# A change to a kernel

A Trainium2 kernel in raw Bass. Each change is traced through the code before it is run; then its result is given, and at the end why.

## The inputs

From the reference program:

~~~python
kernel_name = 'mk_metaformer_d1_conv_nhwc128_321da1'
~~~

The reference program's inputs, by name, type and shape:

~~~text
x: float32 [16, 128, 128, 128]
L0_conv_wq: float32 [128, 128]
L0_conv_bq: float32 [128]
L0_conv_wk: float32 [128, 128]
L0_conv_bk: float32 [128]
L0_conv_wv: float32 [128, 128]
L0_conv_bv: float32 [128]
L0_conv_wo: float32 [128, 128]
L0_conv_bo: float32 [128]
L0_conv_gamma: float32 [128]
L0_conv_beta: float32 [128]
L0_ffn_gate_w: float32 [64, 128]
L0_ffn_gate_b: float32 [64]
L0_ffn_weight1: float32 [64, 129, 512]
L0_ffn_weight2: float32 [64, 513, 128]
~~~

## The kernel

This version passes the check below. Parts that the changes do not touch are left out, as marked.

~~~python
from contextlib import ExitStack
import concourse.bass as bass
from concourse import mybir
F32 = mybir.dt.float32
U32 = mybir.dt.uint32
ALU = mybir.AluOpType
ACT = mybir.ActivationFunctionType
AX = mybir.AxisListType.X
P = 128
W = 128
TI = 4
NI = P // TI
IC = 4
NK = NI // IC
TC = TI * IC
CW = TC * W
IW = TI * W
XR = 4
NO = 3
HEADS = 8
E = 64
K = 8
EPS_C, EPS_O, EPS_T = 1e-6, 1e-5, 1e-5
SI = 8
NS = NI // SI
SW = SI * TI // 2 * P
HID = 512
HC = HID // P
L_LOAD, L_BNA, L_STA, L_U, L_TRU, L_UT, L_GRAM = 0, 6, 10, 11, 17, 18, 19
S_MUT, S_G, S_A1, S_ATT, S_WP, S_MT = 49, 51, 52, 53, 55, 56
L_MY, L_BNO, L_N, L_GB = 57, 58, 59, 60
L_BNZ, L_STZ, L_STORE = 67, 71, 66
# ... lines 33 to 44 stand in the diff
    with ExitStack() as ctx:
        def sb(name, shape, dt=F32):
            return ctx.enter_context(nc.sbuf_tensor(name, shape, dt))
        def bank(name):
            return ctx.enter_context(nc.psum_tensor(name, [P, 512], F32))
        def sem(name):
            return ctx.enter_context(nc.semaphore(name))
        U = sb("U", [P, 2, NK, CW])
        xa = sb("xa", [P, XR, CW])
        UT = sb("UT", [P, 2, IW])
        zT = sb("zT", [P, 2, IW])
        Ls = sb("Ls", [P, 2, TI * E])
        LTS = sb("LTS", [P, 2, SW])
        ident = sb("ident", [P, P])
# ... lines 59 to 78 left out
        stO = sb("stO", [P, 2, TI, 3])
# ... lines 80 to 82 left out
        CD = sb("CD", [P, 2, 2 * NS * K + NS])
        CI = sb("CI", [P, 2, NS * K], U32)
        NM = sb("NM", [P, 2, NS])
        ci = sb("ci", [P, 2, NS * K], U32)
        soff = sb("soff", [P, NS * K])
        XV = sb("XV", [P, 2, NS * K]); XT = sb("XT", [P, 2, NS * K]); XS = sb("XS", [P, 2, NS])
        tv = sb("tv", [P, K]); tp = sb("tp", [P, K], U32); tpf = sb("tpf", [P, K]); ng = sb("ng", [P, 1])
        pos = sb("pos", [P, 2 * NS * K])
        hot = sb("hot", [P, K, 2 * NS * K])
        tok8 = sb("tok8", [P, K]); e8 = sb("e8", [P, K]); eL = sb("eL", [P, 2, NS])
        sm = sb("sm", [P, 2 + 2 * NS])
# ... lines 94 to 108 stand in the diff
                return v.rearrange("p (a b) -> p a b", a=dims[0])
# ... lines 110 to 138 stand in the diff
        O = [bank(f"O{i}") for i in range(NO)]
        L, MB = LM[:, 0:TI * E], LM[:, TI * E:512]
        s_const = sem("s_const"); s_iota = sem("s_iota"); s_setup = sem("s_setup"); s_wtp = sem("s_wtp"); s_wtc = sem("s_wtc")
        s_x = [sem(f"s_x{i}") for i in range(XR)]
        s_acc = [sem(f"s_acc{i}") for i in range(2 * NK)]
        s_store = [sem(f"s_store{i}") for i in range(2 * NK)]
        s_setup_dve = sem("s_setup_dve")
        names = ("a_bn a_var a_ln a_rstd a_mu u_ready tru ut_ready gram mut muts g g_copied a1 a1s att att_s "
                 "nmx pexp prs p_ready wp wps mt mt_ready my o_bn o_var o_ln o_r o_rs n_done pool_g gb "
# ... lines 148 to 158 stand in the diff
            return c if it is None else it * 2 + c
        def cnt(b, per, extra):
            c, it = b
            base = c * per + extra
            return base if it is None else it * (2 * per) + base
        def item(b, t, lag, per=1):
            c, it = b
            off, i = divmod(t - lag, NI)
# ... lines 167 to 172 stand in the diff
        def dma_uses(b, extra=0):
            c, it = b
            base = 16 * (c // 2 + 1 + extra)
            return base if it is None else it * 16 + base
        def bodies(eng, body):
            for c in range(LOOP0):
                body((c, None))
            with eng.Fori(0, LOOPS) as it:
                body((LOOP0, it))
                body((LOOP0 + 1, it))
            for c in range(NB, LAST):
# ... lines 184 to 186 left out
        def utile(b, i, j):
            o = (i % IC) * IW + j * W
            return U[:, b[0] % 2, i // IC, o:o + W]
# ... lines 190 to 194 left out
        def _(sp):
# ... lines 196 to 204 left out
            def body(b):
                for t in range(NI):
                    if r := item(b, t, L_LOAD, IC):
                        a, k = r
                        wait(sp, S["u_ready"], cnt(a, NK, k - XR + 1))
                        bv = val(a)
                        sp.dma_start(xa[:, k % XR:k % XR + 1, :],
                                     x_v[:, bass.ds(bv, 1), k * CW:(k + 1) * CW]).then_inc(s_x[k % XR], 16)
                    if r := item(b, t, L_STORE, IC):
                        a, k = r
                        n = a[0] % 2 * NK + k
                        wait(sp, s_acc[n], dma_uses(a))
                        bv = val(a)
# ... lines 218 to 223 stand in the diff
            sp.dma_start(b1s, w1[:, W, :]).then_inc(s_bias, 16)
            sp.dma_start(b2s, w2[:, HID, :]).then_inc(s_bias, 16)
            def weights(e, n, s, first):
                if not first:
                    sp.wait_ge(R_["o"], n - WR + 1)
                sp.dma_start(wring[:, s:s + 1, 0:HID], w1v[0:W, bass.ds(e, 1), :]).then_inc(s_w[s], 16)
                sp.dma_start(wring[:, s, HID:2 * HID].rearrange("p (a c o) -> p a c o", a=1, c=HC),
                             w2v[:, bass.ds(e, 1), :, :]).then_inc(s_w[s], 16)
            for s in range(WR):
                weights(s, s, s, True)
# ... lines 234 to 241 stand in the diff
            gp.memset(ident[:, :], 0.0).then_inc(s_iota, 1)
            gp.memset(mask[:, :], 0.0).then_inc(s_iota, 1)
            gp.memset(pick[:, :, :], 0.0).then_inc(s_iota, 1)
            pool.wait_ge(s_iota, 3)
            gp.affine_select(out=ident[:, :], in_=ident[:, :], compare_op=ALU.not_equal, fill=1.0, base=0,
                             pattern=[[-1, P]], channel_multiplier=1).then_inc(s_iota, 1)
            hd = P // HEADS
            mv = mask[:, :].rearrange("p (h d) -> p h d", d=hd)
            gp.affine_select(out=mv, in_=mv, compare_op=ALU.is_ge, fill=-1e30, base=0,
                             pattern=[[-hd, HEADS], [0, hd]], channel_multiplier=1).then_inc(s_iota, 1)
            for g in range(2):
                pv = pick[:, g, :].rearrange("p (r e) -> p r e", r=2)
                gp.affine_select(out=pv, in_=pv, compare_op=ALU.not_equal, fill=1.0, base=-g * E,
                                 pattern=[[0, 2], [-1, E]], channel_multiplier=1).then_inc(s_iota, 1)
            pool.wait_ge(s_iota, 7)
            gp.affine_select(out=mv, in_=mv, compare_op=ALU.is_ge, fill=-1e30, base=hd - 1,
                             pattern=[[hd, HEADS], [0, hd]], channel_multiplier=-1).then_inc(s_iota, 1)
            for g in range(2):
                pool.wait_ge(s_iota, 8 + g)
                gp.iota(soff[g * E:(g + 1) * E, :].rearrange("p (s k) -> p s k", k=K),
                        pattern=[[2 * SI * TI // 2, NS], [0, K]], base=g, channel_multiplier=0,
                        allow_small_or_imprecise_dtypes=True).then_inc(s_iota, 1)
            pool.wait_ge(s_iota, 10)
            gp.iota(pos[:, :], pattern=[[1, 2 * NS * K]], base=0, channel_multiplier=0,
                    allow_small_or_imprecise_dtypes=True).then_inc(s_iota, 1)
# ... lines 267 to 272 stand in the diff
                        a, k = r
                        pool.wait_ge(S["a_rstd"], cnt(a, NK, k + 1))
                        wait(pool, S["trz"], cnt(a, NI, IC * k + IC - 2 * NI))
                        wait(pool, s_store[a[0] % 2 * NK + k], dma_uses(a, -1))
                        gp.tensor_tensor(chunk(a, k).rearrange("p (h w) -> p h w", w=W),
                                         xa[:, k % XR, :].rearrange("p (h w) -> p h w", w=W),
                                         rA[:, k % 2, :].unsqueeze(2).to_broadcast([P, TC, W]),
                                         ALU.mult).then_inc(S["u_ready"], 1)
                    if r := item(b, t, L_GB):
                        a, i = r
                        if i % 2 == 1:
                            p = i // 2
                            pool.wait_ge(S["n_done"], cnt(a, NI, i + 1))
                            o = p % 2 * 2 * IW
                            v = chunk(a, i // IC)[:, o:o + 2 * IW].rearrange("p (h w) -> p h w", w=W)
                            gp.tensor_tensor(v, v, gam_b, ALU.mult).then_inc(S["pool_g"], 1)
                            pool.wait_ge(S["pool_g"], cnt(a, NI // 2, p + 1))
                            gp.tensor_tensor(v, v, bet_b, ALU.add).then_inc(S["gb"], 1)
                            if p % 2 == 1:
                                k = i // IC
                                pool.wait_ge(S["gb"], cnt(a, NI // 2, p + 1))
                                bv = val(a)
# ... lines 295 to 331 stand in the diff
        def _(act):
            sc = nc.scalar
            sc.preload_act_table_set("natural_log_exp_and_others")
            def body(b):
                for t in range(NI):
                    if r := item(b, t, L_UT):
                        a, i = r
                        act.wait_ge(S["tru"], cnt(a, NI, i + 1))
                        wait(act, S["gram"], cnt(a, NI, i - 1))
                        sc.activation(UT[:, i % 2, :], T0[:, :], ACT.Copy).then_inc(S["ut_ready"], 1)
                    if r := item(b, t, L_ZT):
                        a, i = r
# ... lines 344 to 356 stand in the diff
                        sc.activation(sO[:, i % 2, :], vO[:, i % 2, :], ACT.Ln).then_inc(S["o_ln"], 1)
                        act.wait_ge(S["o_ln"], cnt(a, NI, i + 1))
                        sc.activation(rO[:, i % 2, :], sO[:, i % 2, :], ACT.Exp, scale=-0.5).then_inc(S["o_r"], 1)
                    if r := item(b, t, L_LTE):
                        a, i = r
                        act.wait_ge(S["tr2"], cnt(a, NI, i + 1))
                        s = i // SI
                        if i % SI == 0:
                            wait(act, S["seg_exp"], cnt(a, NS, s - 1))
# ... lines 366 to 371 stand in the diff
                        sc.activation(sA[:, :], vA[:, :], ACT.Ln).then_inc(S["a_ln"], 1)
                        act.wait_ge(S["a_ln"], cnt(a, NK, k + 1))
                        sc.activation(rA[:, k % 2, :], sA[:, :], ACT.Exp, scale=-0.5).then_inc(S["a_rstd"], 1)
                    if r := item(b, t, L_STZ, IC):
                        a, k = r
                        act.wait_ge(S["z_var"], cnt(a, NK, k + 1))
                        sc.activation(sZ[:, :], vZ[:, :], ACT.Ln).then_inc(S["z_ln"], 1)
                        act.wait_ge(S["z_ln"], cnt(a, NK, k + 1))
                        sc.activation(rZ[:, k % 2, :], sZ[:, :], ACT.Exp, scale=-0.5).then_inc(S["z_r"], 1)
                    if r := item(b, t, L_EXP, SI):
                        a, s = r
                        act.wait_ge(S["seg_nm"], cnt(a, NS, s + 1))
                        sc.activation(LTS[:, s % 2, :], LTS[:, s % 2, :], ACT.Exp, bias=NM[:, a[0] % 2, s:s + 1],
                                      accum_out=CD[:, a[0] % 2, 2 * NS * K + s:2 * NS * K + s + 1]).then_inc(S["seg_exp"], 1)
                    if (r := item(b, t, S_ATT, NI)):
                        a, _ = r
                        act.wait_ge(S["nmx"], cnt(a, 1, 1))
                        sc.activation(At[:, :], At[:, :], ACT.Exp, bias=mx[:, 0:1],
                                      accum_out=mx[:, 1:2]).then_inc(S["pexp"], 1)
                    if (r := item(b, t, S_TEXP, NI)):
                        a, _ = r
# ... lines 393 to 421 stand in the diff
            pe.wait_ge(s_iota, 7)
            pe.wait_ge(s_const, NCONST)
            for n, i in enumerate((0, 1, 3)):
                last = te.transpose(T0[:, n * P:(n + 1) * P], nat[:, i, :], ident[:, :])
            last.then_inc(s_wtp, 1)
            pe.wait_ge(s_setup, 1)
            te.transpose(L[:, 0:E], gwn[:, 1, :], ident[0:E, 0:E]).then_inc(s_wtp, 1)
            pe.wait_ge(s_wtc, 2)
            def product(a, i):
                if i == 0:
                    pe.wait_ge(S["mt_ready"], cnt(a, 1, 1))
                wait(pe, S["n_done"], cnt(a, NI, i - NO + 1 if i >= NO else i - 1))
# ... lines 434 to 436 left out
            def body(b):
                for t in range(NI):
                    if (r := item(b, t, L_MY)) and r[1] >= 2:
                        product(*r)
                    if r := item(b, t, L_GRAM):
# ... lines 442 to 445 left out
                        for j in range(TI):
                            v = UT[:, i % 2, j * W:(j + 1) * W]
                            last = te.matmul(G[:, 0:P], v, v, start=(i == 0 and j == 0), stop=False)
# ... lines 449 to 496 left out
                    if r := item(b, t, L_TR2):
# ... lines 498 to 500 left out
                        for j in range(TI // 2):
                            last = te.transpose(LT[:, j * P:(j + 1) * P], Ls[:, i % 2, j * P:(j + 1) * P], ident[:, :])
                        last.then_inc(S["tr2"], 1)
                    if r := item(b, t, L_LOG):
# ... lines 505 to 511 left out
                        for j in range(TI):
                            last = te.matmul(L[:, j * E:(j + 1) * E], zT[:, i % 2, j * W:(j + 1) * W], gwT[:, :],
                                             start=True, stop=True)
                        last.then_inc(S["lg"], 1)
                    if r := item(b, t, L_TRZ):
                        a, i = r
                        if i % IC == 0:
                            pe.wait_ge(s_acc[a[0] % 2 * NK + i // IC], dma_uses(a))
                        wait(pe, S["zt_ready"], cnt(a, NI, i))
                        for j in range(TI):
                            last = te.transpose(T1[:, j * W:(j + 1) * W], utile(a, i, j), ident[:, :])
# ... lines 523 to 575 stand in the diff
            dve.wait_ge(s_const, NCONST)
            chain = [0]
            def link(ins):
# ... lines 579 to 581 left out
            link(ve.tensor_scalar(hbk[:, :], bqk[:, 1, :], float(HW), None, ALU.mult))
            link(ve.tensor_reduce(gws[:, 0:1], gwn[:, 0, :], AX, ALU.add))
            link(ve.tensor_scalar(gws[:, 1:2], gws[:, 0:1], 1.0 / W, None, ALU.mult))
            ve.tensor_scalar(gwn[:, 1, :], gwn[:, 0, :], gws[:, 1:2], None, ALU.subtract).then_inc(s_setup, 1)
            dve.wait_ge(s_wtp, 1)
            ve.tensor_copy(wT[:, :, :], T0[:, 0:3 * P].rearrange("p (n f) -> p n f", n=3)).then_inc(s_wtc, 1)
# ... lines 588 to 590 left out
            def body(b):
                for t in range(NI):
# ... lines 593 to 596 left out
                    if r := item(b, t, L_BNO):
                        a, i = r
                        dve.wait_ge(S["my"], cnt(a, NI, i + 1))
                        for n in range(TI // 2):
                            last = ve.bn_stats(stO[:, i % 2, 2 * n:2 * n + 2, :].rearrange("p n s -> p (n s)"), pair(O[i % NO], n))
# ... lines 602 to 612 left out
                    if (r := item(b, t, S_TOP, NI)):
# ... lines 614 to 631 left out
                        M = 2 * NS * K
# ... lines 633 to 670 left out
                    if r := item(b, t, L_BNA):
                        a, i = r
                        k = i // IC
                        if i % IC == 0:
                            c, it = a
                            base = 16 * (2 * c + k // XR + 1)
                            dve.wait_ge(s_x[k % XR], base if it is None else it * 64 + base)
                            wait(dve, S["a_mu"], cnt(a, NK, k - 1))
                        for n in range(TI // 2):
                            j = i % IC * TI + 2 * n
                            last = ve.bn_stats(stA[:, k % 2, j:j + 2, :].rearrange("p n s -> p (n s)"), pair(xa[:, k % XR, :], j // 2))
                        last.then_inc(S["a_bn"], 1)
                    if r := item(b, t, L_STA, IC):
                        a, k = r
# ... lines 685 to 690 stand in the diff
                        if i % IC == 0:
                            dve.wait_ge(s_acc[a[0] % 2 * NK + k], dma_uses(a))
                        for n in range(TI // 2):
                            j = i % IC * TI + 2 * n
                            last = ve.bn_stats(stZ[:, k % 2, j:j + 2, :].rearrange("p n s -> p (n s)"), pair(chunk(a, k), j // 2))
                        last.then_inc(S["z_bn"], 1)
                    if r := item(b, t, L_STZ, IC):
# ... lines 698 to 707 stand in the diff
                        dve.wait_ge(S["lt_done"], cnt(a, NI, SI * s + SI))
                        if s == 0:
                            wait(dve, S["cross"], cnt(a, 1, -1))
                        dve.sem_inc(S["tick"], 1)
                        ve.max(CD[:, q, s * K:(s + 1) * K], LTS[:, s % 2, :]).then_inc(S["seg_v"], 1)
                    if (r := item(b, t, L_MAXI, SI)):
# ... lines 714 to 716 left out
                        dve.sem_inc(S["tick"], 1)
                        ve.max_index(CI[:, q, s * K:(s + 1) * K], CD[:, q, s * K:(s + 1) * K], LTS[:, s % 2, :]).then_inc(S["seg_i"], 1)
                        ve.tensor_scalar(NM[:, q, s:s + 1], CD[:, q, s * K:s * K + 1], -1.0, None, ALU.mult).then_inc(S["seg_nm"], 1)
# ... lines 720 to 730 left out
                    if (r := item(b, t, S_TOP + 1, NI)):
                        a, _ = r
                        M = 2 * NS * K
                        dve.wait_ge(S["t1"], cnt(a, 4, 4))
                        xt = XT[:, :, :].rearrange("p g n -> p (g n)").unsqueeze(1).to_broadcast([P, K, M])
# ... lines 736 to 738 left out
                    if (r := item(b, t, S_FIN, NI)):
                        a, _ = r
                        dve.wait_ge(S["texp"], cnt(a, 1, 1))
                        ve.tensor_tensor(sm[:, 2:2 + 2 * NS], eL[:, :, :].rearrange("p g n -> p (g n)"),
                                         XS[:, :, :].rearrange("p g n -> p (g n)"), ALU.mult).then_inc(S["t2"], 1)
                        dve.wait_ge(S["t2"], cnt(a, 5, 3))
                        ve.tensor_reduce(sm[:, 0:1], sm[:, 2:2 + 2 * NS], AX, ALU.add).then_inc(S["t2"], 1)
# ... lines 746 to 748 left out
                        bv = val(a)
                        for g in range(2):
                            h = slice(g * E, (g + 1) * E)
# ... lines 752 to 824 stand in the diff
    import numpy as np
    import concourse.bacc as bacc
    from concourse.bass_utils import run_bass_kernel_spmd as run
# ... lines 828 to 838 left out
~~~

## The check

Each version is built for the chip and then run in the instruction-level simulator with its race detector on. The run must end, and the outputs must be finite and agree with the reference within bounds. A version can fail by a data race, a semaphore race, a deadlock, NaN or inf, wrong values, a read of memory that it has not written, or a refusal by the build. The simulator fills memory that was never written with NaN and refuses most reads of bytes that still belong to an earlier tile. The race detector takes semaphore waits and drains, with what follows from them, as order. Queue order serves between TensorE's matmuls and transposes, except in the row-tile case below; on another engine it does not order a compute instruction's write after an earlier compute instruction's read, whatever the distance. It also counts as data races, when nothing orders them, two engines on one PSUM bank and 32-partition quadrant, reads included; two matmuls from different row tiles of one tiling mode into one bank and quadrant; and two Pool instructions in which different Q7 cores both read or both write the same 16 partitions, the cores being counted from each operand's start partition. A wait on an engine's compute instruction covers its earlier compute instructions. Most reads of SBUF or PSUM bytes last written under another tensor's name are refused, padding included.

## Change 1, to the kernel above

~~~diff
--- before.py
+++ after.py
@@ -33,12 +33,14 @@
 L_TRZ, L_ZT, L_LOG, L_SC, L_TR2, L_LTE = 70, 71, 72, 73, 73, 74
 L_MAX, L_MAXI, L_EXP = 82, 86, 87
 S_CAND, S_CROSS, S_TOP, S_TEXP, S_FIN = 111, 112, 112, 114, 115
+S_GATH, S_POOL, STEP = 68, 70, 1
 def program(nc, x, wq, bq, wk, bk, wv, wo, gamma, beta, gate_w, gate_b, w1, w2, out):
     NB = x.shape[0]
     HW = x.shape[2] * x.shape[3]
     SCALE = float(HW) ** -0.5
     LOOP0, LOOPS = 4, (NB - 4) // 2
-    LAST = NB + (S_FIN + NI - 1) // NI
+    LAST = NB + 3
+    assert LAST * NI > S_FIN + (NB - 1) * NI and LAST * NI > NB * NI + S_POOL + STEP * (NB - 1)
     x_v = x.rearrange("b c h w -> c b (h w)")
     out_v = out.rearrange("b c h w -> c b (h w)")
     rows_v = out.rearrange("b c h w -> (b c h) w")
@@ -94,15 +96,15 @@
         top8 = sb("top8", [P, K])
         TV = sb("TV", [P, NB * 4])
         TK = sb("TK", [P, NB * 4])
-        TKG = sb("TKG", [P, NB * 4], U32)
-        room = U[:, :, :, :].rearrange("p a k n -> p (a k n)")
-        used = [0]
-        def place(*dims, dt=F32, parts=P):
+        halves = [U[:, h, :, :].rearrange("p k n -> p (k n)") for h in range(2)]
+        used = [0, 0]
+        def place(h, *dims, dt=F32, parts=P):
             n = 1
             for d in dims:
                 n *= d
-            v = room[0:parts, used[0]:used[0] + n]
-            used[0] += n
+            assert used[h] + n <= NK * CW, (h, used)
+            v = halves[h][0:parts, used[h]:used[h] + n]
+            used[h] += n
             if dt is not F32:
                 v = v.bitcast(dt)
             if len(dims) == 2:
@@ -110,29 +112,29 @@
             if len(dims) == 3:
                 return v.rearrange("p (a b c) -> p a b c", a=dims[0], b=dims[1])
             return v
-        Q = place(NB, 4 * P, parts=E)
-        before = place(4, 4 * P)
-        EQ = place(2, 4, 4 * P)
-        D = place(2, 4 * P)
-        R = place(2, 4, W)
-        RC = place(2, 4, W)
-        fold = place(E)
-        FV = place(2, 4, E)
-        FW = place(2, 4, E)
-        allone = place(P)
-        tvb = place(2, 4); tkb = place(2, 4); wvb = place(2, 4); nfirst = place(2, 4)
-        idx = place(2, 4, dt=U32); idxs = place(NB * 4, dt=U32); idxq = place(2, 4, dt=U32)
-        boff = place(NB, 4); tkg_f = place(NB * 4)
-        stR = place(2, 4, 3); vR = place(2, 4); sR = place(2, 4); rR = place(2, 4)
-        junk = place(4 * P)
-        sel = place(E, NB, parts=E)
-        b1s = place(HID, parts=E); b2s = place(W, parts=E)
-        PT = place(E, NB)
-        HT = place(2, HC * NB)
-        OT = place(NB, E)
-        OB = place(2, E); OE = place(2, W, parts=E); QB = place(2, 4 * P, parts=E); C = place(2, 4 * P)
+        EQ = place(0, NB, 4, P)
+        D = place(0, 2, 4, P)
+        first = place(0, 2, 4, P)
+        before = place(0, P)
+        fold = place(0, E)
+        FW = place(0, 2, 4, E)
+        allone = place(0, P)
+        wvb = place(0, 2, 4); nfirst = place(0, 2, 4)
+        idx = place(0, NB, 4, dt=U32)
+        idxs = place(0, NB, 4, dt=U32)
+        rowf = place(0, NB, 4); boff = place(0, NB)
+        stR = place(0, 2, 4, 3); vR = place(0, 2, 4); sR = place(0, 2, 4); rR = place(0, 2, 4)
+        PT = place(0, E, NB)
+        b1s = place(1, HID, parts=E); b2s = place(1, W, parts=E)
+        b1T = place(1, HC, E); b2T = place(1, E)
+        HB = place(1, 2, HC * NB); HT = place(1, 2, HC * NB)
+        OT = place(1, NB, 2, E)
+        V = place(1, 2, 4, W)
+        CS = 4
+        C = place(1, CS, 4, W)
         WR = 8
-        wring = xa[:, :, :].rearrange("p a (b n) -> p (a b) n", n=2 * HID)
+        wring = place(1, WR, 2 * HID)
+        R = xa[:, :, :].rearrange("p a (b j w) -> p (a b) j w", j=4, w=W)
         w1v = w1.rearrange("e d h -> d e h")
         w2v = w2[:, 0:HID, :].rearrange("e (c p) o -> p e c o", p=P)
         T0, T1, G, LM, LT = (bank(n) for n in ("T0", "T1", "G", "LM", "LT"))
@@ -148,11 +150,11 @@
                  "z_bn z_var z_ln z_r trz zt_ready lg l_scaled tr2 lt_done seg_v seg_i seg_nm seg_exp "
                  "tick c1 cand cross crossed t1 t2 texp fin").split()
         S = {n: sem("s_" + n) for n in names}
-        s_tail = sem("s_tail"); s_prep = sem("s_prep"); s_bias = sem("s_bias"); s_tkg = sem("s_tkg")
-        s_rows = [sem("s_rows0"), sem("s_rows1")]; s_sc = [sem("s_sc0"), sem("s_sc1")]
+        s_tail = sem("s_tail"); s_prep = sem("s_prep"); s_bias = sem("s_bias")
+        s_rows = [sem(f"s_rows{i}") for i in range(2)]; s_sc = [sem(f"s_sc{i}") for i in range(CS)]
         s_w = [sem(f"s_w{i}") for i in range(WR)]
-        tnames = ("cols idx diag row eq eqn fv qmm q_done cn cnf idxs rbn rvar rln rr cen wv fw pmm p_done "
-                  "h ht o ot ob obt oe qb cmm c tick_pe tick_pool").split()
+        tnames = ("rowf idx diag row eq fst nf idxs rbn rvar rln rr wv cen fw pmm p_done "
+                  "bt btc h hb ht o ot xt v cmm c").split()
         R_ = {n: sem("r_" + n) for n in tnames}
         def val(b):
             c, it = b
@@ -167,6 +169,10 @@
             if it is None and not 0 <= c + off < NB:
                 return None
             return ((c + off, it), i // per) if i % per == 0 else None
+        def late(b, t, start):
+            c, it = b
+            n, rest = divmod((c - NB) * NI + t - start, STEP)
+            return n if it is None and rest == 0 and 0 <= n < NB else None
         def wait(eng, s, value):
             if not (isinstance(value, int) and value <= 0):
                 eng.wait_ge(s, value)
@@ -218,6 +224,7 @@
                         sp.dma_start(out_v[:, bass.ds(bv, 1), k * CW:(k + 1) * CW],
                                      U[:, a[0] % 2, k:k + 1, :]).then_inc(s_store[n], 16)
             bodies(sp, body)
+            sp.wait_ge(S["trz"], NB * NI)
             for n in range(2 * NK):
                 sp.wait_ge(s_store[n], 16 * (NB // 2))
             sp.sem_inc(s_tail, 1)
@@ -234,8 +241,8 @@
             with sp.Fori(1, E // WR) as g:
                 for s in range(WR):
                     weights(g * WR + s, g * WR + s, s, False)
-            for q in range(2):
-                sp.wait_ge(s_sc[q], 64 * (NB // 2))
+            for q in range(CS):
+                sp.wait_ge(s_sc[q], 64 * (NB // CS))
         @block.gpsimd
         def _(pool):
             gp = nc.gpsimd
@@ -267,6 +274,21 @@
             pool.wait_ge(s_const, NCONST)
             gam_b = gam[:, :].unsqueeze(1).to_broadcast([P, 2 * TI, W])
             bet_b = bet[:, :].unsqueeze(1).to_broadcast([P, 2 * TI, W])
+            def gather(n):
+                if n == 0:
+                    pool.wait_ge(s_tail, 1)
+                    gp.memset(before, 1.0).then_inc(s_prep, 1)
+                    gp.memset(allone, 1.0).then_inc(s_prep, 1)
+                    gp.iota(boff, pattern=[[HW, NB]], base=0, channel_multiplier=0,
+                            allow_small_or_imprecise_dtypes=True).then_inc(s_prep, 1)
+                    pool.wait_ge(s_prep, 3)
+                    gp.affine_select(out=before, in_=before, compare_op=ALU.is_gt, fill=0.0,
+                                     base=0, pattern=[[-1, P]], channel_multiplier=1).then_inc(s_prep, 1)
+                pool.wait_ge(R_["idx"], n + 1)
+                for j in range(4):
+                    gp.indirect_dma_start(out=R[:, n, j, :], out_offset=None, in_=rows_v,
+                                          in_offset=bass.IndirectOffsetOnAxis(ap=idx[:, n, j:j + 1], axis=0),
+                                          ).then_inc(s_rows[n % 2], 16)
             def body(b):
                 for t in range(NI):
                     if r := item(b, t, L_U, IC):
@@ -295,37 +317,20 @@
                                 gp.dma_start(U[:, a[0] % 2, k:k + 1, :],
                                              x_v[:, bass.ds(bv, 1), k * CW:(k + 1) * CW],
                                              accum_op=ALU.add).then_inc(s_acc[a[0] % 2 * NK + k], 16)
+                    if (n := late(b, t, S_GATH)) is not None:
+                        gather(n)
             bodies(pool, body)
-            pool.wait_ge(s_tail, 1)
-            gp.memset(before, 1.0).then_inc(s_prep, 1)
-            gp.memset(sel, 0.0).then_inc(s_prep, 1)
-            gp.memset(allone, 1.0).then_inc(s_prep, 1)
-            pool.wait_ge(s_prep, 3)
-            gp.iota(boff, pattern=[[HW // W * P // P * W, NB], [0, 4]], base=0, channel_multiplier=0,
-                    allow_small_or_imprecise_dtypes=True).then_inc(s_prep, 1)
-            gp.affine_select(out=sel, in_=sel, compare_op=ALU.not_equal, fill=1.0, base=0,
-                             pattern=[[-1, E], [0, NB]], channel_multiplier=1).then_inc(s_prep, 1)
-            for j in range(4):
-                gp.affine_select(out=before[:, j, :], in_=before[:, j, :], compare_op=ALU.is_gt, fill=0.0,
-                                 base=P * j, pattern=[[-1, 4 * P]], channel_multiplier=1).then_inc(s_prep, 1)
-            with pool.Fori(0, NB // 2) as g:
-                for q in range(2):
-                    n = g * 2 + q
-                    pool.wait_ge(R_["idx"], n + 1)
-                    pool.sem_inc(R_["tick_pool"], 1)
-                    for j in range(4):
-                        gp.indirect_dma_start(out=R[:, q, j, :], out_offset=None, in_=rows_v,
-                                              in_offset=bass.IndirectOffsetOnAxis(ap=idx[:, q, j:j + 1], axis=0),
-                                              ).then_inc(s_rows[q], 16)
-            with pool.Fori(0, NB // 2) as g:
-                for q in range(2):
-                    n = g * 2 + q
-                    pool.wait_ge(R_["c"], n + 1)
-                    pool.sem_inc(R_["tick_pool"], 1)
-                    for j in range(4):
+            for g in range(0, NB, CS):
+                for j in range(4):
+                    for n in range(g, g + CS):
+                        q = n % CS
+                        if j == 0:
+                            pool.wait_ge(R_["c"], n + 1)
+                        else:
+                            pool.wait_ge(s_sc[q], (n // CS) * 64 + j * 16)
                         gp.indirect_dma_start(out=rows_v,
-                                              out_offset=bass.IndirectOffsetOnAxis(ap=idxq[:, q, j:j + 1], axis=0),
-                                              in_=C[:, q, j * P:(j + 1) * P], in_offset=None,
+                                              out_offset=bass.IndirectOffsetOnAxis(ap=idxs[:, n, j:j + 1], axis=0),
+                                              in_=C[:, q, j, :], in_offset=None,
                                               bounds_check=NB * P * P - 1, oob_is_err=False,
                                               compute_op=ALU.add).then_inc(s_sc[q], 16)
         @block.scalar
@@ -344,13 +349,6 @@
                         act.wait_ge(S["trz"], cnt(a, NI, i + 1))
                         wait(act, S["lg"], cnt(a, NI, i - 1))
                         sc.activation(zT[:, i % 2, :], T1[:, :], ACT.Copy).then_inc(S["zt_ready"], 1)
-                    if r := item(b, t, L_N):
-                        a, i = r
-                        act.wait_ge(S["o_rs"], cnt(a, NI, i + 1))
-                        for j in range(TI):
-                            last = sc.activation(utile(a, i, j), O[i % NO][:, j * W:(j + 1) * W], ACT.Identity,
-                                                 scale=rO[:, i % 2, j:j + 1], bias=mO[:, i % 2, j:j + 1])
-                        last.then_inc(S["n_done"], 1)
                     if r := item(b, t, L_BNO):
                         a, i = r
                         act.wait_ge(S["o_var"], cnt(a, NI, i + 1))
@@ -366,6 +364,13 @@
                         o = i % SI * TI * E
                         sc.activation(LTS[:, s % 2, o:o + TI * E], LT[:, 0:TI * E], ACT.Identity,
                                       bias=gb2[:, 0:1]).then_inc(S["lt_done"], 1)
+                    if r := item(b, t, L_N):
+                        a, i = r
+                        act.wait_ge(S["o_rs"], cnt(a, NI, i + 1))
+                        for j in range(TI):
+                            last = sc.activation(utile(a, i, j), O[i % NO][:, j * W:(j + 1) * W], ACT.Identity,
+                                                 scale=rO[:, i % 2, j:j + 1], bias=mO[:, i % 2, j:j + 1])
+                        last.then_inc(S["n_done"], 1)
                     if r := item(b, t, L_STA, IC):
                         a, k = r
                         act.wait_ge(S["a_var"], cnt(a, NK, k + 1))
@@ -393,29 +398,24 @@
                         act.wait_ge(S["t1"], cnt(a, 4, 4))
                         sc.activation(e8[:, :], tv[:, :], ACT.Exp, bias=ng[:, 0:1])
                         sc.activation(eL[:, :, :], XV[:, :, 0:NS * K:K], ACT.Exp, bias=ng[:, 0:1]).then_inc(S["texp"], 1)
+                    if (n := late(b, t, S_POOL)) is not None:
+                        act.wait_ge(R_["rvar"], n + 1)
+                        sc.activation(sR[:, n % 2, :], vR[:, n % 2, :], ACT.Ln).then_inc(R_["rln"], 1)
+                        act.wait_ge(R_["rln"], n + 1)
+                        sc.activation(rR[:, n % 2, :], sR[:, n % 2, :], ACT.Exp, scale=-0.5).then_inc(R_["rr"], 1)
+                    if (n := late(b, t, S_POOL + 1)) is not None:
+                        act.wait_ge(R_["pmm"], n + 1)
+                        sc.activation(PT[:, :, n:n + 1], O[n % 2][:, 0:E].unsqueeze(2), ACT.Copy).then_inc(R_["p_done"], 1)
             bodies(act, body)
-            with act.Fori(0, NB // 2) as g:
-                for q in range(2):
-                    n = g * 2 + q
-                    act.wait_ge(R_["rvar"], n + 1)
-                    sc.activation(sR[:, q, :], vR[:, q, :], ACT.Ln).then_inc(R_["rln"], 1)
-                    act.wait_ge(R_["rln"], n + 1)
-                    sc.activation(rR[:, q, :], sR[:, q, :], ACT.Exp, scale=-0.5).then_inc(R_["rr"], 1)
-                    act.wait_ge(R_["qmm"], n + 1)
-                    sc.activation(Q[:, bass.ds(n, 1), :], O[q][0:E, :].unsqueeze(1), ACT.Copy).then_inc(R_["q_done"], 1)
-                    act.wait_ge(R_["pmm"], n + 1)
-                    sc.activation(PT[:, :, bass.ds(n, 1)], (L, LT)[q][:, 0:E].unsqueeze(2), ACT.Copy).then_inc(R_["p_done"], 1)
             with act.Fori(0, E // 2) as g:
                 for q in range(2):
                     n = g * 2 + q
-                    act.wait_ge(R_["h"], n + 1)
-                    sc.activation(HT[:, q, :], (G, O[2])[q][:, 0:HC * NB], ACT.Gelu).then_inc(R_["ht"], 1)
-            with act.Fori(0, NB // 2) as g:
-                for q in range(2):
-                    n = g * 2 + q
-                    act.wait_ge(R_["cmm"], n + 1)
-                    act.wait_ge(R_["qb"], n + 1)
-                    sc.activation(C[:, q, :], O[q][:, :], ACT.Copy).then_inc(R_["c"], 1)
+                    act.wait_ge(R_["hb"], n + 1)
+                    sc.activation(HT[:, q, :], HB[:, q, :], ACT.Gelu).then_inc(R_["ht"], 1)
+            for n in range(NB):
+                act.wait_ge(R_["cmm"], n + 1)
+                wait(act, s_sc[n % CS], n // CS * 64)
+                sc.activation(C[:, n % CS, :, :].rearrange("p j w -> p (j w)"), O[n % 2][:, :], ACT.Copy).then_inc(R_["c"], 1)
         @block.tensor
         def _(pe):
             te = nc.tensor
@@ -523,53 +523,58 @@
                         last.then_inc(S["trz"], 1)
                     if (r := item(b, t, L_MY)) and r[1] < 2:
                         product(*r)
+                    if (n := late(b, t, S_POOL)) is not None:
+                        pe.wait_ge(R_["diag"], n + 1)
+                        te.matmul(O[2][:, :], allone, D[:, n % 2, :, :].rearrange("p j w -> p (j w)"),
+                                  start=True, stop=True).then_inc(R_["row"], 1)
+                    if (n := late(b, t, S_POOL + 1)) is not None:
+                        pe.wait_ge(R_["fw"], n + 1)
+                        wait(pe, R_["p_done"], n - 1)
+                        for j in range(4):
+                            last = te.matmul(O[n % 2][:, 0:E], R[:, n, j, :], FW[:, n % 2, j, :], start=(j == 0), stop=(j == 3))
+                        last.then_inc(R_["pmm"], 1)
             bodies(pe, body)
-            pe.wait_ge(s_prep, 9)
             pe.wait_ge(s_bias, 32)
-            with pe.Fori(0, NB // 2) as g:
-                for q in range(2):
-                    n = g * 2 + q
-                    pe.wait_ge(R_["diag"], n + 1)
-                    te.matmul((T0, T1)[q][:, :], allone, D[:, q, :], start=True, stop=True).then_inc(R_["row"], 1)
-                    pe.wait_ge(R_["fv"], n + 1)
-                    for j in range(4):
-                        last = te.matmul(O[q][0:E, :], FV[:, q, j, :], EQ[:, q, j, :], start=(j == 0), stop=(j == 3))
-                    last.then_inc(R_["qmm"], 1)
-                    pe.wait_ge(R_["fw"], n + 1)
-                    for j in range(4):
-                        last = te.matmul((L, LT)[q][:, 0:E], RC[:, q, j, :], FW[:, q, j, :], start=(j == 0), stop=(j == 3))
-                    last.then_inc(R_["pmm"], 1)
+            for c in range(HC):
+                te.transpose(G[:, c * E:(c + 1) * E], b1s[:, c * P:(c + 1) * P], ident[0:E, 0:E])
+            te.transpose(G[:, HC * E:(HC + 1) * E], b2s, ident[0:E, 0:E]).then_inc(R_["bt"], 1)
+            pe.wait_ge(R_["btc"], 1)
             pe.wait_ge(R_["p_done"], NB)
-            def experts(g):
+            def hidden(n, s, uses):
+                pe.wait_ge(s_w[s], uses)
+                for c in range(HC):
+                    last = te.matmul((G, O[2])[s % 2][:, c * NB:(c + 1) * NB], wring[:, s, c * P:(c + 1) * P],
+                                     PT[:, bass.ds(n, 1), :], start=True, stop=True)
+                last.then_inc(R_["h"], 1)
+            def output(n, s):
+                pe.wait_ge(R_["ht"], n + 1)
+                wait(pe, R_["ot"], n - 1)
+                for c in range(HC):
+                    last = te.matmul((T0, T1)[s % 2][:, 0:NB], wring[:, s, HID + c * P:HID + (c + 1) * P],
+                                     HT[:, s % 2, c * NB:(c + 1) * NB], start=(c == 0), stop=(c == HC - 1))
+                last.then_inc(R_["o"], 1)
+            hidden(0, 0, 32)
+            for s in range(1, WR):
+                hidden(s, s, 32)
+                output(s - 1, s - 1)
+            with pe.Fori(1, E // WR) as g:
                 for s in range(WR):
-                    q = s % 2
-                    n = g * WR + s
-                    pe.wait_ge(s_w[s], g * 32 + 32)
-                    for c in range(HC):
-                        h = (G, O[2])[q][:, c * NB:(c + 1) * NB]
-                        te.matmul(h, wring[:, s, c * P:(c + 1) * P], PT[:, bass.ds(n, 1), :], start=True, stop=False)
-                        last = te.matmul(h, b1s[:, c * P:(c + 1) * P], sel[:, bass.ds(n, 1), :], start=False, stop=True)
-                    last.then_inc(R_["h"], 1)
-                    pe.wait_ge(R_["ht"], n + 1)
-                    wait(pe, R_["ot"], n - 1)
-                    for c in range(HC):
-                        te.matmul((T0, T1)[q][:, 0:NB], wring[:, s, HID + c * P:HID + (c + 1) * P],
-                                  HT[:, q, c * NB:(c + 1) * NB], start=(c == 0), stop=False)
-                    te.matmul((T0, T1)[q][:, 0:NB], b2s, sel[:, bass.ds(n, 1), :], start=False, stop=True).then_inc(R_["o"], 1)
-            experts(0)
-            with pe.Fori(1, E // WR) as g:
-                experts(g)
-            with pe.Fori(0, NB // 2) as g:
-                for q in range(2):
-                    n = g * 2 + q
-                    pe.wait_ge(R_["ob"], n + 1)
-                    pe.sem_inc(R_["tick_pe"], 1)
-                    te.transpose((T0, T1)[q][0:E, 0:P], OB[:, q, :], ident[:, :]).then_inc(R_["obt"], 1)
-                    pe.wait_ge(R_["qb"], n + 1)
-                    for j in range(4):
-                        last = te.matmul(O[q][:, j * P:(j + 1) * P], QB[:, q, j * P:(j + 1) * P], OE[:, q, :],
-                                         start=True, stop=True)
-                    last.then_inc(R_["cmm"], 1)
+                    hidden(g * WR + s, s, g * 32 + 32)
+                    output(g * WR + s - 1, (s - 1) % WR)
+            output(E - 1, WR - 1)
+            pe.wait_ge(R_["ot"], E)
+            def turn(n):
+                te.transpose((T0, T1)[n % 2][:, 0:P], OT[:, n, :, :].rearrange("p g e -> p (g e)"), ident[:, :]).then_inc(R_["xt"], 1)
+            turn(0)
+            for n in range(NB):
+                if n + 1 < NB:
+                    wait(pe, R_["v"], n)
+                    turn(n + 1)
+                pe.wait_ge(R_["v"], n + 1)
+                wait(pe, R_["c"], n - 1)
+                for j in range(4):
+                    last = te.matmul(O[n % 2][:, j * P:(j + 1) * P], EQ[:, n, j, :], V[:, n % 2, j, :], start=True, stop=True)
+                last.then_inc(R_["cmm"], 1)
         @block.vector
         def _(dve):
             ve = nc.vector
@@ -685,6 +690,10 @@
                         dve.wait_ge(S["a_bn"], cnt(a, NI, IC * k + IC))
                         wait(dve, S["u_ready"], cnt(a, NK, k - 1))
                         ve.tensor_scalar(vA[:, :], stA[:, k % 2, :, 2], 1.0 / W, EPS_C, ALU.mult, ALU.add).then_inc(S["a_var"], 1)
+                    if r := item(b, t, L_BNO):
+                        a, i = r
+                        dve.wait_ge(S["o_r"], cnt(a, NI, i + 1))
+                        ve.scalar_tensor_tensor(mO[:, i % 2, :], stO[:, i % 2, :, 1], -1.0, rO[:, i % 2, :], ALU.mult, ALU.mult).then_inc(S["o_rs"], 1)
                     if r := item(b, t, L_BNZ):
                         a, i = r
                         k = i // IC
@@ -698,10 +707,6 @@
                         a, k = r
                         dve.wait_ge(S["z_bn"], cnt(a, NI, IC * k + IC))
                         ve.tensor_scalar(vZ[:, :], stZ[:, k % 2, :, 2], 1.0 / W, EPS_T, ALU.mult, ALU.add).then_inc(S["z_var"], 1)
-                    if r := item(b, t, L_BNO):
-                        a, i = r
-                        dve.wait_ge(S["o_r"], cnt(a, NI, i + 1))
-                        ve.scalar_tensor_tensor(mO[:, i % 2, :], stO[:, i % 2, :, 1], -1.0, rO[:, i % 2, :], ALU.mult, ALU.mult).then_inc(S["o_rs"], 1)
                     if r := item(b, t, L_MAX, SI):
                         a, s = r
                         q = a[0] % 2
@@ -752,73 +757,75 @@
                             ve.tensor_scalar(TV[h, bass.ds(bv * 4, 4)], e8[h, g * 4:g * 4 + 4], sm[h, 1:2], None, ALU.mult)
                             last = ve.tensor_copy(TK[h, bass.ds(bv * 4, 4)], tok8[h, g * 4:g * 4 + 4])
                         last.then_inc(S["fin"], 1)
+                    if (n := late(b, t, S_GATH)) is not None:
+                        if n == 0:
+                            dve.wait_ge(s_prep, 4)
+                            ve.tensor_tensor(fold, ident[:, 0:E], ident[:, E:2 * E], ALU.add)
+                        dve.wait_ge(S["fin"], n + 1)
+                        ve.tensor_scalar(rowf[:, n, :], TK[:, n * 4:n * 4 + 4], boff[:, n:n + 1], None, ALU.add).then_inc(R_["rowf"], 1)
+                        dve.wait_ge(R_["rowf"], n + 1)
+                        ve.tensor_copy(idx[:, n, :], rowf[:, n, :]).then_inc(R_["idx"], 1)
+                    if (n := late(b, t, S_POOL)) is not None:
+                        q = n % 2
+                        ve.tensor_tensor(D[:, q, :, :], ident[:, :].unsqueeze(1).to_broadcast([P, 4, P]),
+                                         TK[:, n * 4:n * 4 + 4].unsqueeze(2).to_broadcast([P, 4, P]), ALU.mult).then_inc(R_["diag"], 1)
+                        dve.wait_ge(s_rows[q], 64 * (n // 2 + 1))
+                        for m in range(2):
+                            last = ve.bn_stats(stR[:, q, 2 * m:2 * m + 2, :].rearrange("p n s -> p (n s)"),
+                                               R[:, n, 2 * m:2 * m + 2, :].rearrange("p h w -> p w h"))
+                        last.then_inc(R_["rbn"], 1)
+                        dve.wait_ge(R_["rbn"], n + 1)
+                        ve.tensor_scalar(vR[:, q, :], stR[:, q, :, 2], 1.0 / W, EPS_T, ALU.mult, ALU.add).then_inc(R_["rvar"], 1)
+                        ve.tensor_tensor(R[:, n, :, :], R[:, n, :, :], stR[:, q, :, 1].unsqueeze(2).to_broadcast([P, 4, W]),
+                                         ALU.subtract).then_inc(R_["cen"], 1)
+                        dve.wait_ge(R_["rr"], n + 1)
+                        ve.tensor_tensor(wvb[:, q, :], TV[:, n * 4:n * 4 + 4], rR[:, q, :], ALU.mult).then_inc(R_["wv"], 1)
+                        dve.wait_ge(R_["wv"], n + 1)
+                        wait(dve, R_["pmm"], n - 1)
+                        ve.tensor_tensor(FW[:, q, :, :], fold.unsqueeze(1).to_broadcast([P, 4, E]),
+                                         wvb[:, q, :].unsqueeze(2).to_broadcast([P, 4, E]), ALU.mult).then_inc(R_["fw"], 1)
+                    if (n := late(b, t, S_POOL + 1)) is not None:
+                        q = n % 2
+                        dve.wait_ge(R_["row"], n + 1)
+                        ve.tensor_tensor(EQ[:, n, :, :], O[2][:, :].rearrange("p (j w) -> p j w", j=4),
+                                         TK[:, n * 4:n * 4 + 4].unsqueeze(2).to_broadcast([P, 4, P]), ALU.is_equal).then_inc(R_["eq"], 1)
+                        dve.wait_ge(R_["eq"], n + 1)
+                        ve.tensor_tensor(first[:, q, :, :], EQ[:, n, :, :], before.unsqueeze(1).to_broadcast([P, 4, P]),
+                                         ALU.mult).then_inc(R_["fst"], 1)
+                        dve.wait_ge(R_["fst"], n + 1)
+                        ve.tensor_reduce(nfirst[:, q, :], first[:, q, :, :], AX, ALU.add).then_inc(R_["nf"], 1)
+                        dve.wait_ge(R_["nf"], 2 * n + 1)
+                        ve.tensor_scalar(nfirst[:, q, :], nfirst[:, q, :], 0.5, float(1 << 20), ALU.is_gt, ALU.mult).then_inc(R_["nf"], 1)
+                        dve.wait_ge(R_["nf"], 2 * n + 2)
+                        ve.tensor_tensor(idxs[:, n, :], nfirst[:, q, :], rowf[:, n, :], ALU.add).then_inc(R_["idxs"], 1)
             bodies(dve, body)
-            dve.wait_ge(s_tail, 1)
-            dve.wait_ge(s_prep, 9)
-            ve.tensor_tensor(fold, ident[:, 0:E], ident[:, E:2 * E], ALU.add).then_inc(s_tkg, 1)
-            dve.wait_ge(S["fin"], NB)
-            ve.tensor_tensor(tkg_f, TK[:, :], boff.rearrange("p a b -> p (a b)"), ALU.add).then_inc(s_tkg, 1)
-            dve.wait_ge(s_tkg, 2)
-            ve.tensor_copy(TKG[:, :], tkg_f).then_inc(s_tkg, 1)
-            dve.wait_ge(s_tkg, 3)
-            with dve.Fori(0, NB // 2) as g:
-                for q in range(2):
-                    n = g * 2 + q
-                    ve.tensor_copy(tvb[:, q, :], TV[:, bass.ds(n * 4, 4)])
-                    ve.tensor_copy(tkb[:, q, :], TK[:, bass.ds(n * 4, 4)]).then_inc(R_["cols"], 1)
-                    ve.tensor_copy(idx[:, q, :], TKG[:, bass.ds(n * 4, 4)]).then_inc(R_["idx"], 1)
-                    dve.wait_ge(R_["cols"], n + 1)
-                    for j in range(4):
-                        last = ve.tensor_scalar(D[:, q, j * P:(j + 1) * P], ident[:, :], tkb[:, q, j:j + 1], None, ALU.mult)
-                    last.then_inc(R_["diag"], 1)
-                    for j in range(4):
-                        ve.tensor_scalar(FV[:, q, j, :], fold, tvb[:, q, j:j + 1], None, ALU.mult)
-                    dve.wait_ge(R_["row"], n + 1)
-                    for j in range(4):
-                        last = ve.tensor_scalar(EQ[:, q, j, :], (T0, T1)[q][:, :], tkb[:, q, j:j + 1], None, ALU.is_equal)
-                    last.then_inc(R_["fv"], 1)
-                    dve.wait_ge(R_["fv"], n + 1)
-                    for j in range(4):
-                        ve.tensor_tensor_reduce(junk, EQ[:, q, j, :], before[:, j, :], 1.0, 0.0, ALU.mult, ALU.add,
-                                                nfirst[:, q, j:j + 1]).then_inc(R_["cn"], 1)
-                        dve.wait_ge(R_["cn"], n * 4 + j + 1)
-                    ve.tensor_scalar(nfirst[:, q, :], nfirst[:, q, :], 0.5, float(1 << 20), ALU.is_gt, ALU.mult).then_inc(R_["cnf"], 1)
-                    dve.wait_ge(R_["cnf"], n + 1)
-                    ve.tensor_tensor(idxs[:, bass.ds(n * 4, 4)], nfirst[:, q, :], tkg_f[:, bass.ds(n * 4, 4)], ALU.add).then_inc(R_["idxs"], 1)
-                    dve.wait_ge(s_rows[q], g * 64 + 64)
-                    for m in range(2):
-                        last = ve.bn_stats(stR[:, q, 2 * m:2 * m + 2, :].rearrange("p n s -> p (n s)"),
-                                           R[:, q, 2 * m:2 * m + 2, :].rearrange("p h w -> p w h"))
-                    last.then_inc(R_["rbn"], 1)
-                    dve.wait_ge(R_["rbn"], n + 1)
-                    ve.tensor_scalar(vR[:, q, :], stR[:, q, :, 2], 1.0 / W, EPS_T, ALU.mult, ALU.add).then_inc(R_["rvar"], 1)
-                    ve.tensor_tensor(RC[:, q, :, :], R[:, q, :, :], stR[:, q, :, 1].unsqueeze(2).to_broadcast([P, 4, W]), ALU.subtract)
-                    dve.wait_ge(R_["rr"], n + 1)
-                    ve.tensor_tensor(wvb[:, q, :], tvb[:, q, :], rR[:, q, :], ALU.mult).then_inc(R_["wv"], 1)
-                    dve.wait_ge(R_["wv"], n + 1)
-                    for j in range(4):
-                        last = ve.tensor_scalar(FW[:, q, j, :], fold, wvb[:, q, j:j + 1], None, ALU.mult)
-                    last.then_inc(R_["fw"], 1)
-            with dve.Fori(0, E // 2) as g:
-                for q in range(2):
-                    n = g * 2 + q
-                    dve.wait_ge(R_["o"], n + 1)
-                    ve.tensor_copy(OT[:, :, bass.ds(n, 1)], (T0, T1)[q][:, 0:NB].unsqueeze(2)).then_inc(R_["ot"], 1)
-            dve.wait_ge(R_["ot"], E)
-            dve.wait_ge(R_["q_done"], NB)
-            dve.wait_ge(R_["idxs"], NB)
-            def spread(g):
-                for q in range(2):
-                    n = g * 2 + q
-                    wait(dve, s_sc[q], g * 64)
-                    ve.tensor_copy(OB[:, q:q + 1, :], OT[:, bass.ds(n, 1), :]).then_inc(R_["ob"], 1)
-                    ve.tensor_copy(idxq[:, q, :], idxs[:, bass.ds(n * 4, 4)])
-                    ve.tensor_copy(QB[:, q:q + 1, :], Q[:, bass.ds(n, 1), :])
-                    dve.wait_ge(R_["obt"], n + 1)
-                    ve.tensor_copy(OE[:, q, :], (T0, T1)[q][0:E, 0:P]).then_inc(R_["qb"], 1)
-            spread(0)
-            with dve.Fori(1, NB // 2) as g:
-                spread(g)
+            dve.wait_ge(R_["bt"], 1)
+            ve.tensor_copy(b1T, G[:, 0:HC * E].rearrange("p (c e) -> p c e", e=E))
+            ve.tensor_copy(b2T, G[:, HC * E:(HC + 1) * E]).then_inc(R_["btc"], 1)
+            dve.wait_ge(R_["btc"], 1)
+            def hidden(n, s):
+                dve.wait_ge(R_["h"], n + 1)
+                ve.tensor_tensor(HB[:, s % 2, :].rearrange("p (c b) -> p c b", b=NB),
+                                 (G, O[2])[s % 2][:, 0:HC * NB].rearrange("p (c b) -> p c b", b=NB),
+                                 b1T[:, :, bass.ds(n, 1)].to_broadcast([P, HC, NB]), ALU.add).then_inc(R_["hb"], 1)
+            def output(n, s):
+                dve.wait_ge(R_["o"], n + 1)
+                ve.tensor_tensor(OT[:, :, :, bass.ds(n, 1)],
+                                 (T0, T1)[s % 2][:, 0:NB].unsqueeze(2).unsqueeze(3).to_broadcast([P, NB, 2, 1]),
+                                 b2T[:, bass.ds(n, 1)].unsqueeze(2).unsqueeze(3).to_broadcast([P, NB, 2, 1]), ALU.add).then_inc(R_["ot"], 1)
+            hidden(0, 0)
+            hidden(1, 1)
+            output(0, 0)
+            with dve.Fori(1, E // 2) as g:
+                for s in range(2):
+                    hidden(g * 2 + s, s)
+                    output(g * 2 + s - 1, 1 - s)
+            output(E - 1, 1)
+            for n in range(NB):
+                dve.wait_ge(R_["xt"], n + 1)
+                wait(dve, R_["cmm"], n - 1)
+                ve.tensor_tensor(V[:, n % 2, :, :], (T0, T1)[n % 2][:, 0:P].unsqueeze(1).to_broadcast([P, 4, W]),
+                                 TV[:, n * 4:n * 4 + 4].unsqueeze(2).to_broadcast([P, 4, W]), ALU.mult).then_inc(R_["v"], 1)
 _INS = ["x", "L0_conv_wq", "L0_conv_bq", "L0_conv_wk", "L0_conv_bk", "L0_conv_wv", "L0_conv_wo", "L0_conv_gamma",
         "L0_conv_beta", "L0_ffn_gate_w", "L0_ffn_gate_b", "L0_ffn_weight1", "L0_ffn_weight2"]
 def kernel(**inputs):
~~~

### Trace

1. The hunks in order:
 - Constants: `S_GATH, S_POOL, STEP = 68, 70, 1`, and `LAST = NB + 3` with an assert.
 - `place` now allocates inside `halves[0]` and `halves[1]` of U. `wring` moves to half 1 and `R` is laid over `xa`.
 - Semaphores: `s_tkg` is dropped, `s_sc` becomes CS = 4 semaphores, and the `tnames` change.
 - `late` is added.
 - SP: `sp.wait_ge(S["trz"], NB * NI)` before the `s_store` waits and `sem_inc(s_tail)`. Its final waits change.
 - Pool: `gather(n)` is called inside the body, and the scatters are unrolled over C slots.
 - ACT: L_N moves after L_LTE, late pooling blocks are added, then the HB, HT and C stages.
 - PE: late `row` and `pmm` matmuls, bias transposes into G, skewed experts, then `turn` and the final matmuls.
 - DVE: `o_rs` moves earlier, late blocks are added (gather indices, D, stats, EQ), then HB, OT and V.

2. Space. Each half holds NK * CW = 8 * 2048 = 16384 floats. Half 1 takes wring 8 * 1024 = 8192, V 1024 and C 2048, with b1s 512, b2s 128, b1T 256, b2T 64. With NB = 16, HB and HT take 128 each and OT takes 2048. That is about 14.5k. Half 0 takes EQ 8192, D 1024, first 1024, FW 512, PT 1024 and small pieces, about 12.5k. R covers 4 * 4 = 16 slots of 4 * 128, which suits NB = 16. The asserts hold.

3. Time positions. Let D = (c - NB) * 32 + t in the trailing bodies. For the last image, c + off = NB - 1, so an item with lag L and index i runs at D = L - 32 + i. `late(b, t, S_GATH)` gives n = D - 68. The last body is c = NB + 2, so D reaches 95. S_FIN runs at D = 115 - 32 = 83, and gather n = 15 also falls at 83, after the FIN block in DVE order. Its wait `fin >= n + 1` closes. The latest late block is at 71 + 15 = 86, inside 95. The shorter `LAST` loses nothing.

4. Moved blocks. On DVE, `o_rs` now precedes BNZ and still waits `o_r`. ACT's BNO produces `o_r` after `o_var`. ACT's L_N waits `o_rs` and now stands after LTE. N (lag 59) and BNO (lag 58) differ by one tick, so at a given t BNO handles the next index. LTE needs `tr2` at lag 73, from the preceding tick. Nothing in these blocks waits on a later N in the same tick.

5. The tail gate. Question: does anything block before `s_tail` can fire? The chain, read from the printed code:
 - DVE at D = 68, n = 0: `dve.wait_ge(s_prep, 4)`.
 - Pool at D = 68, n = 0: `pool.wait_ge(s_tail, 1)`, and all four `s_prep` increments follow that wait.
 - SP: `sp.wait_ge(S["trz"], NB * NI)` precedes `sp.sem_inc(s_tail, 1)`.

 `trz` counts one per L_TRZ item, so NB * NI is reached only by i = 31 of the last image. With lag 70 that is D = 70 - 32 + 31 = 69 on PE.

6. What PE needs before that transpose. PE's order inside a tick is L_TR2, then L_LOG, then L_TRZ. At D = 69:
 - TR2 (lag 73) handles i = 28 and transposes `Ls[:, i % 2, ...]`.
 - LOG (lag 72) handles i = 29 and writes `L`.
 - TRZ handles i = 31.

 The transpose of i = 28 reads the scaled logits, announced by `l_scaled`, the name between `lg` and `tr2`. The producer stage is L_SC = 73, so i = 28 is produced at D = 69.

7. Which engine runs L_SC? The ACT body is printed in full: UT, ZT, BNO, LTE, N, STA, STZ, EXP, ATT, TEXP and the late blocks, with no L_SC. The Pool body is printed too, holding L_U, L_GB and the gather, and the Trainium skill's page on PSUM says GpSimd cannot touch PSUM, where `L` lies. PE writes PSUM only, so it cannot write `Ls`. DMA cannot read PSUM either. DVE remains, in one of its left-out parts (593 to 596 or 720 to 730). Wherever it stands, those lines are inside DVE's `for t` loop.

8. Counting DVE. At D = 68 its L_SC item is i = 68 + 32 - 73 = 27, so `l_scaled` for the last image reaches 28. The late block closes tick 68 and waits for `s_prep` 4. Item i = 28 stands at D = 69, behind that wait. The instruction waits sit in DVE's own stream, so it cannot pass it.

9. Could PE reach TRZ i = 31 anyway? Its TR2 i = 28 comes first in the stream and needs `l_scaled` 29. The wait itself is in left-out lines 498 to 500. Without it the transpose would read `Ls` unordered, which the passing kernel could not do under the race detector. Earlier stages all progress: TRZ i = 30 runs at D = 68, LOG i = 28 runs at D = 68 after `l_scaled` 28, and ACT's ZT i = 30 waits for `trz` 31 and `lg` 29, both present. PE therefore arrives at TR2 i = 28 and stops.

10. The ring is closed: DVE waits `s_prep`, Pool waits `s_tail`, SP waits `trz` NB * NI, PE waits `l_scaled` 29, and DVE owes that increment after its wait. No other line increments `s_tail` or the first four of `s_prep`. The old code had its `s_tail` waits after `bodies`, with all of L_SC issued beforehand, so this ring did not exist. Schedule timing does not matter and neither does NB.

11. Remaining places, briefly. The HB and OT pipelines on PE and DVE alternate consistently: PE does hidden(0), hidden(1), output(0), and DVE does the same. C slots are guarded by `s_sc[n % CS]` at n // CS * 64, and scatters by j * 16 steps. V waits `cmm` n - 1. R over `xa` is gathered after the `s_tail` gate, when all stores are done. These need the gate to open first.

12. Weighing: the ring in step 10 stands on every schedule and occurs before any of the later phases can run. The unprinted piece is the exact placement of L_SC on DVE, and either candidate place leads to the same stop. The forecast is a hang in the trailing body at ticks 68 and 69.

Verdict before the run: it deadlocks (chance of passing: 6 in 100).

### Result

The version deadlocked.

~~~text
DeadlockException: Deadlock detected!
simulate(): machine quiescent with 12 timeline(s) still parked — deadlock:
  Core 0: DVE waits for PL, PL waits for SP, SP waits for PE, PE waits for DVE.
  The program has branches, so an instruction said to be still to come may never run.
  Core 0: DVE is stuck at I-16566 (TensorTensor, kernel.py:763): s_prep (Sem200) is 0 and must be >= 4. PL I-1520 (Memset, kernel.py:280) would add 1, but PL is stuck at it; 3 more instructions would add to it.
  Core 0: PL is stuck at I-1520 (Memset, kernel.py:280): s_tail (Sem199) is 0 and must be >= 1. SP I-447 (EventSemaphore, just before kernel.py:231) would add 1, but comes 8 instructions after I-439, where SP is stuck.
  Core 0: SP is stuck at I-439 (EventSemaphore, just after kernel.py:224): s_trz (Sem180) is 511 and must be >= 512. PE I-11975 (Matmult, kernel.py:522) would add 1, but comes 11 instr
~~~

## Trying a fix

Step 10's ring: `s_prep` 0 of 4, `s_tail` 0 of 1, `s_trz` 511 of 512. A repair needs the `S_GATH` blocks after tick 69; 70 does it. Also, `row` reuses `O[2]` before `eq`, and one-tick spacing keeps `s_rows` waits ahead of gather n + 2.

~~~diff
--- before.py
+++ after.py
@@ -34,5 +34,5 @@
 L_MAX, L_MAXI, L_EXP = 82, 86, 87
 S_CAND, S_CROSS, S_TOP, S_TEXP, S_FIN = 111, 112, 112, 114, 115
-S_GATH, S_POOL, STEP = 68, 70, 1
+S_GATH, S_POOL, STEP = 70, 71, 1
 def program(nc, x, wq, bq, wk, bk, wv, wo, gamma, beta, gate_w, gate_b, w1, w2, out):
     NB = x.shape[0]
@@ -526,4 +526,5 @@
                     if (n := late(b, t, S_POOL)) is not None:
                         pe.wait_ge(R_["diag"], n + 1)
+                        wait(pe, R_["eq"], n)
                         te.matmul(O[2][:, :], allone, D[:, n % 2, :, :].rearrange("p j w -> p (j w)"),
                                   start=True, stop=True).then_inc(R_["row"], 1)
~~~

At tick 69 DVE issues `l_scaled` 29 before any late block, so PE reaches the last `trz` and `s_tail` opens. The last late block falls at 87, inside 95. The `eq` wait closes no ring: DVE's previous `EQ` needs only the previous `row`. Gather n + 2 now follows the `s_rows` wait for n. The risk is a fault in the tail phases, which have never run, or a bank shared in left-out lines; passing looks likelier than not. Chance of passing: 72 in 100.

The patched version passed the check.

The pass confirms that the patch cures the deadlock; it was not run on a chip. The `eq` wait and the spacing have code reasons, but no run tested either alone. Gather and pooling are now one tick apart instead of two. "after tick 69": 69 itself would likely do, since the late block ends DVE's tick. "needs only the previous `row`": before image n's `EQ`, DVE must also pass image n + 1's `s_rows`, `rr` and `pmm` waits, none of which needs `row` n + 1.

## Why change 1 failed

The deciding rule comes from the code: each engine passes its waits in stream order, so a wait placed ahead of work that its own release depends on can never be met. Before the change, `bodies` ended first and put all that work ahead of the gate. A chip would hang too; the Trainium skill's page on hangs lists an unsatisfiable set of semaphore waits as a usual cause (not run).

The trace in hindsight. The forecast of a hang was right, and steps 5, 6, 8 and 10 decided it. Steps 7 to 9, and the try's sentence on `l_scaled` 29, rested on left-out lines for L_SC and the TR2 wait; the message settles that PE waits for DVE, but not on which semaphore. Step 7 named too few places for L_SC: DVE's loop has other left-out lines, such as 633 to 670, though all of them stand before the late blocks.

Step 11 passed over two hazards that the failing run never reached: `row` n + 1 overwrites `O[2]` with no wait on `eq`, and gather n + 2 can fill `s_rows[n % 2]` before DVE's wait for n. The patched version orders both.

To carry over. When work gated by a tail semaphore moves into a skewed pipeline loop, compute the tick of its first wait and the tick of the last item that the gate counts. Check that every engine that blocks on the gate, directly or through another engine, has what that item needs from it ahead of the blocking wait in its own stream.
